# A change to a kernel

A Trainium2 kernel in raw Bass. Each change is traced through the code before it is run; then its result is given, and at the end why.

## The inputs

From the reference program:

~~~python
kernel_name = 'mk_flamingo_gated_d4_seqx_r8_4bab1d'
~~~

The reference program's inputs, by name, type and shape:

~~~text
x: float32 [16, 128, 128]
ctx_1024: float32 [16, 128, 128]
itok_SxS2_0_2016: int32 [128, 128]
g_xattn: float32 [4]
g_ffn: float32 [4]
L0_xattn_Wg: float32 [128, 8]
L0_xattn_bg: float32 [8]
L0_xattn_W1: float32 [8, 128, 512]
L0_xattn_b1: float32 [8, 512]
L0_xattn_W2: float32 [8, 512, 128]
L0_xattn_b2: float32 [8, 128]
L0_ffn_w1: float32 [512, 128]
L0_ffn_b1: float32 [512]
L0_ffn_w2: float32 [128, 512]
L0_ffn_b2: float32 [128]
L1_xattn_Wq: float32 [128, 128]
L1_xattn_Wk: float32 [128, 128]
L1_xattn_Wv: float32 [128, 128]
L1_xattn_Wo: float32 [128, 128]
L1_ffn_sel_w: float32 [1024, 128]
L1_ffn_sel_b: float32 [1024]
L1_ffn_comp_w: float32 [8, 128, 128]
L1_ffn_comp_b: float32 [8, 128]
L2_xattn_igate_w: float32 [8, 384]
L2_xattn_igate_b: float32 [8]
L2_xattn_fgate_w: float32 [8, 384]
L2_xattn_fgate_b: float32 [8]
L2_xattn_rpe: float32 [2017, 128]
L2_xattn_ln_w: float32 [128]
L2_xattn_ln_b: float32 [128]
L2_ffn_router_w: float32 [8, 128]
L2_ffn_w1: float32 [8, 128, 512]
L2_ffn_b1: float32 [8, 512]
L2_ffn_w2: float32 [8, 512, 128]
L2_ffn_b2: float32 [8, 128]
L3_xattn_Wq: float32 [128, 128]
L3_xattn_Wk: float32 [128, 128]
L3_xattn_Wv: float32 [128, 128]
L3_xattn_gru_wi: float32 [384, 128]
L3_xattn_gru_wh: float32 [384, 128]
L3_xattn_gru_bi: float32 [384]
L3_xattn_gru_bh: float32 [384]
L3_xattn_slot_norm_w: float32 [128]
L3_xattn_input_norm_w: float32 [128]
L3_ffn_W1: float32 [512, 128]
L3_ffn_b1: float32 [512]
L3_ffn_W2: float32 [128, 512]
L3_ffn_b2: float32 [128]
~~~

## The kernel

This version passes the check below. Parts that the changes do not touch are left out, as marked.

~~~python
import concourse.bass as bass
from concourse import mybir
from contextlib import ExitStack
B, S, D = 16, 128, 128
T = B * S
CW = 512
NCH = T // CW
BC = CW // S
E, F = 8, 512
FT = F // 128
NH1, HD1 = 16, D // 16
BLK, NBLK = 64, S // 64
NC = 8
NH2, HD2 = 8, D // 8
HALF = B // 2
CAP = int(S * 2.0 / E) + 1
ITERS = 3
LAYERS = 8
# ... lines 19 to 23 left out
COL_AT = {}
# ... lines 25 to 27 left out
def flamingo_kernel(nc, ins, out, stop=LAYERS):
    f32, bf16, f16, f8, i32 = (mybir.dt.float32, mybir.dt.bfloat16, mybir.dt.float16,
                               mybir.dt.float8e4, mybir.dt.int32)
    ALU, ACT, AX = mybir.AluOpType, mybir.ActivationFunctionType, mybir.AxisListType.X
    ADD, SUB, MUL, MAX, MIN = ALU.add, ALU.subtract, ALU.mult, ALU.max, ALU.min
    with ExitStack() as ctx:
        def sb(name, shape, dt=f32):
            return ctx.enter_context(nc.sbuf_tensor(name, shape, dt))
        def sem(name):
            return ctx.enter_context(nc.semaphore(name))
        xT = sb("xT", [D, T])
        nT = sb("nT", [D, T])
        cT = sb("cT", [D, T])
        big = sb("big", [128, 20480])
        wA = big[:, 0:2 * E * F]
# ... lines 43 to 53 stand in the diff
        idx = sb("idx", [128, S], i32)
        vx = sb("vx", [S, B * NH2 * (HD2 + 1)])
        y4 = sb("y4", [128, CW])
        small = sb("small", [128, 2048])
        identb = sb("identb", [128, 128], bf16)
        maskb = sb("maskb", [128, S], bf16)
        hm16b = sb("hm16b", [128, NH1], bf16)
        gkv = sb("gkv", [128, B * 2 * NH2])
        ones = sb("ones", [128, 128])
        eps5 = sb("eps5", [128, 1])
        eps6 = sb("eps6", [128, 1])
        one1 = sb("one1", [128, 1])
        gt = sb("gt", [128, LAYERS])
# ... lines 67 to 69 left out
        ps = ctx.enter_context(nc.psum_tensor("ps", [128, 8 * 512], f32))
        def bank(n, w=512):
            return ps[:, 512 * n:512 * n + w]
        def col(name, j=0):
            at = COL_AT[name][0] + j
            return wcols[:, at:at + 1]
        ident = consts[:, 0:128]
        tri = consts[:, 128:256]
        mean_w = consts[:, 256:384]
        maskneg = consts[:, 384:512]
        centre_w = consts[:, 512:640]
        hm16 = consts[:, 640:640 + NH1]
        hm8 = consts[:, 640 + NH1:640 + NH1 + NH2]
# ... lines 83 to 88 stand in the diff
        gru_w = wA[:, 3 * D:9 * D]
        l3f_w = wA[:, 9 * D:9 * D + 2 * F]
        tern = wA[:, 9 * D + 2 * F:9 * D + 3 * F].bitcast(f16)
        def cs(c):
            return slice(c * CW, (c + 1) * CW)
        def tok(b):
            return slice(b * S, (b + 1) * S)
        LOADS = {"const": 1, "cols": 3, "gate": 1, "ctx": 2, "l0f": 2, "l1x": 1, "l1f": 1, "l2x": 1, "l2f": 1, "l3": 3}
        LOADS.update({"x0": 1, "x1": 1})
        LOADS.update({"experts%d" % j: 8 if stop > 5 else 4 for j in range(E // 2)})
# ... lines 99 to 104 left out
        s_x = sem("x_updated")
        s_cen = sem("ln_centred")
        s_sq = sem("ln_squared")
        s_var = sem("ln_var")
        s_rstd = sem("ln_rstd")
        s_norm = sem("ln_normed")
# ... lines 111 to 115 left out
        def loaded(eng, k, n=None):
            eng.wait_ge(s_load[k], 16 * (n or LOADS[k]))
        block = ctx.enter_context(nc.Block())
        class Chain:
            def __init__(self, eng, s):
                self.eng, self.s, self.n = eng, s, 0
            def __call__(self, ins):
                self.n += 1
                ins.then_inc(self.s, 1)
                self.eng.wait_ge(self.s, self.n)
        def sems(layer, names):
            return {k: sem(layer + "_" + k) for k in names.split()}
# ... lines 128 to 134 stand in the diff
        M5 = sems("moe5", "logit exp_in exp score scT_ps sel sel_ps ntok_ps ntok onehot gval xg_ps xg xg_lo gT_ps gT "
                  "up act down y ytok_ps ytok out_ps")
        X6 = sems("slot", "csq pn side_ps side sq var rstd s_ps ein e attn "
                  "u_ps rinv u rz_ps g_ps rz t n slots")
        F7 = sems("ffn7", "sum thr tern up act lo lo_pool down")
        ORDER = [("cen", 0), ("cen", 1), ("var", 0), ("cen", 2), ("var", 1), ("cen", 3), ("var", 2), ("var", 3)]
        CEN = (4, 0, 0, 0, 4, 0, 3, 0)
        VAR = (2, 4, 6, 6, 0, 6, 0, 4)
        SPLIT = (0, 7)
        def pe_norm(te, i):
            if i == 0:
                loaded(te, "const")
            if i == 4:
                te.wait_ge(F3["best"], NC * NCH // 2)
                te.wait_ge(F3["cand"], NC * NCH // 2)
                te.wait_ge(X4["peT_act"], PG)
            for part, c in ORDER:
                n = NCH * i + c
                if part == "cen":
                    if i == 0:
                        loaded(te, "x1" if c else "x0")
                    else:
                        te.wait_ge(s_x, NCH * (i - 1) + c + 1)
                    te.matmul(bank(CEN[i] + c), centre_w, xT[:, cs(c)], start=True, stop=True).then_inc(s_cen, 1)
                else:
# ... lines 160 to 162 left out
                    te.matmul(bank(VAR[i] + c % 2), mean_w, nT[:, cs(c)], start=True, stop=True).then_inc(s_var, 1)
            te.wait_ge(s_norm, NCH * (i + 1))
        def act_norm(act, link, i):
            if i == 0:
                act.wait_ge(s_set, 4)
            for part, c in ORDER:
                n = NCH * i + c
                if part == "cen":
                    act.wait_ge(s_cen, n + 1)
                    act.activation(nT[:, cs(c)], bank(CEN[i] + c), ACT.Square).then_inc(s_sq, 1)
                else:
                    act.wait_ge(s_var, n + 1)
                    link(act.activation(nT[:, cs(c)], bank(VAR[i] + c % 2), ACT.Ln, bias=eps5[:]))
                    act.activation(nT[:, cs(c)], nT[:, cs(c)], ACT.Exp, scale=-0.5).then_inc(s_rstd, 1)
        def dve_norm(dve, i):
            for c in range(NCH):
                n = NCH * i + c
                dve.wait_ge(s_rstd, n + 1)
                dve.tensor_tensor(nT[:, cs(c)], bank(CEN[i] + c), nT[:, cs(c)], MUL).then_inc(s_norm, 1)
                if i in SPLIT:
                    m = NCH * SPLIT.index(i) + c
                    dve.wait_ge(s_norm, n + 1)
                    dve.tensor_copy(x16[:, c, 0, :], nT[:, cs(c)]).then_inc(s_hi, 1)
                    dve.wait_ge(s_hi, m + 1)
                    dve.tensor_tensor(x16[:, c, 1, :], nT[:, cs(c)], x16[:, c, 0, :], SUB).then_inc(s_lo, 1)
        W_UP = 64.0
# ... lines 189 to 193 left out
        PARTS = ((0, 0), (1, 0), (0, 1))
# ... lines 195 to 197 left out
        def sm(at, n=B * E):
            return small[:, at:at + n]
# ... lines 200 to 211 left out
        def dve_w_lo(dve, e):
            dve.wait_ge(M0["w_hi"], e + 1)
            dve.scalar_tensor_tensor(w16[:, e, 1, :], stage[:, e % 4, :], W_UP, w16[:, e, 0, :], MUL, SUB).then_inc(M0["w16"], 1)
# ... lines 215 to 220 left out
        def act_w_hi(act, e):
            loaded(act, "experts%d" % (e // 2), 4)
            act.activation(w16[:, e, 0, :], stage[:, e % 4, :], ACT.Copy, scale=W_UP).then_inc(M0["w_hi"], 1)
# ... lines 224 to 265 left out
        def pe_moe_out(te, c):
# ... lines 267 to 271 left out
            for t in range(BC):
                dst = bank(6)[:, t * S:(t + 1) * S]
# ... lines 274 to 276 left out
        def act_moe(act):
            act.wait_ge(M0["w_hi"], 1)
            act_w_hi(act, 1)
            for k in range(NCH * E):
                for f in range(FT):
# ... lines 282 to 288 left out
                    act.activation(h16[:, k % 2, 0, f, :], bank(f), ACT.Relu, bias=b, scale=1 / W_UP).then_inc(M0["act"], 1)
                if k + 2 < E:
                    act_w_hi(act, k + 2)
                if k == 0:
                    act.wait_ge(M0["exp_in"], 1)
                    act.activation(ex, ex, ACT.Exp).then_inc(M0["exp"], 1)
                if k % E == E // 2 + 1:
                    act.wait_ge(M0["combT_ps"], k // E + 1)
                    act.activation(combT[:, cs(k // E)], ps[0:E, 3584:4096], ACT.Copy).then_inc(M0["combT"], 1)
        def dve_moe_lo(dve, k):
            for f in range(FT):
                dve.wait_ge(M0["act"], FT * k + f + 1)
                dve.tensor_tensor(h16[:, k % 2, 1, f, :], h32[:, f, :], h16[:, k % 2, 0, f, :], SUB).then_inc(M0["lo"], 1)
        def dve_moe(dve):
            for k in range(NCH * E):
# ... lines 304 to 311 left out
                for t in range(BC):
                    y = bank(4 + k % 2)[:, t * D:(t + 1) * D]
                    w = comb_dn[:, c * BC + t, e:e + 1]
                    if e == 0:
                        ins_ = dve.tensor_scalar(acc[:, t, :], y, w, None, MUL)
                    else:
                        ins_ = dve.scalar_tensor_tensor(acc[:, t, :], y, w, acc[:, t, :], MUL, ADD)
                ins_.then_inc(M0["acc"], 1)
# ... lines 320 to 323 left out
        def dve_moe_out(dve, c):
            dve.wait_ge(M0["out_ps"], c + 1)
            dve.scalar_tensor_tensor(xT[:, cs(c)], bank(6), gt[:, 0:1], xT[:, cs(c)], MUL, ADD).then_inc(s_x, 1)
# ... lines 327 to 332 left out
        def dve_layer0(dve, link):
            loaded(dve, "cols")
            loaded(dve, "gate")
            dve.tensor_tensor(ctx_w[:, E:], gate_w[:, 2 * NH2:4 * NH2], gate_w[:, 4 * NH2:6 * NH2], ADD).then_inc(X4["ctx_w"], 1)
# ... lines 337 to 345 left out
            dve.tensor_tensor(gkv[:].rearrange("p (b g) -> p b g", b=B), ctx_ps[:, :, E:], gb, ADD).then_inc(X4["gkv"], 1)
            link(dve.tensor_reduce(red, lg, AX, MAX))
            dve.tensor_tensor(ex, lg, per_b(red), SUB).then_inc(M0["exp_in"], 1)
# ... lines 349 to 358 left out
            dve.wait_ge(M0["exp"], 1)
# ... lines 360 to 367 left out
        w2q = small[:, 0:FT * D // 4].bitcast(f8).rearrange("p (t d) -> p t d", t=FT)
        hq = work[:, 0:2 * FT * CW // 4].bitcast(f8).rearrange("p (r t n) -> p r t n", r=2, t=FT)
        o16 = work[:, 2048:2048 + CW].bitcast(f16).rearrange("p (r n) -> p r n", r=2)
        def pe_layer1(te):
            pe_norm(te, 1)
            loaded(te, "l0f")
            for c in range(NCH + 1):
                if c < NCH:
                    for f in range(FT):
                        if c:
# ... lines 378 to 383 stand in the diff
                    te.wait_ge(F1["act"], FT * (k + 1))
                    if k >= 2:
                        te.wait_ge(F1["o16"], k - 1)
                    for f in range(FT):
                        mm = te.matmul(bank(4 + k % 2), w2q[:, f, :], hq[:, k % 2, f, :],
                                       start=(f == 0), stop=(f == FT - 1))
                    mm.then_inc(F1["down"], 1)
        def act_layer1(act, link):
            act_norm(act, link, 1)
            loaded(act, "l0f")
            act.activation(w2q, l0f_w2.rearrange("p (t d) -> p t d", t=FT), ACT.Copy,
                           saturate=False).then_inc(F1["w2q"], 1)
            link(act.activation(bq16[:], col("l0f_b2"), ACT.Copy))
            link(act.activation(bq[:], bq16[:], ACT.Copy))
            for c in range(NCH + 1):
                if c < NCH:
                    for f in range(FT):
                        act.wait_ge(F1["up"], FT * c + f + 1)
                        if c >= 2:
# ... lines 403 to 408 stand in the diff
                    if k >= 2:
                        act.wait_ge(s_x, NCH + k - 1)
                    act.activation(o16[:, k % 2, :], bank(4 + k % 2), ACT.Identity, bias=bq[:]).then_inc(F1["o16"], 1)
# ... lines 412 to 615 stand in the diff
        best = work[:, 4096:4096 + CW2]
        take = work[:, 5120:5120 + 2 * CW2].bitcast(i32).rearrange("p (r n) -> p r n", r=2)
        def pe_layer3(te):
            pe_norm(te, 3)
            loaded(te, "l1f")
            for k in range(NC * NCH // 2):
                n = NC - 1 - k % NC
                for w, first_bank, done in ((n, 0, "sel"), (NC + n, 4, "comp")):
                    if done == "sel" and k >= 2:
# ... lines 625 to 627 left out
                    at = first_bank + (2 * (k % 2) if done == "sel" else 0)
# ... lines 629 to 635 left out
        def act_layer3(act, link):
            act_norm(act, link, 3)
            for k in range(NC * NCH // 2):
# ... lines 639 to 641 left out
                dst = val[:, k // NC, :] if k % NC == 0 else cand[:, k % 2, :]
                act.activation(dst, ps[:, 2048:2048 + CW2], ACT.Identity,
                               bias=col("l1f_comp_b", NC - 1 - k % NC)).then_inc(F3["cand"], 1)
                for r in range(2):
                    act.wait_ge(X4["peT_ps"], 2 * k + r + 1)
                    act.activation(*turned(k, r), ACT.Copy).then_inc(X4["peT_act"], 1)
        def dve_layer3(dve, link):
            dve_norm(dve, 3)
            for k in range(NC * NCH // 2):
# ... lines 651 to 656 left out
                if k % NC == 0:
                    dve.tensor_scalar(best, sel, b, None, ADD).then_inc(F3["best"], 1)
                    continue
                dve.scalar_tensor_tensor(take[:, k % 2, :], sel, b, best, ADD, ALU.is_ge).then_inc(F3["take"], 1)
                dve.scalar_tensor_tensor(best, sel, b, best, ADD, MAX).then_inc(F3["best"], 1)
# ... lines 662 to 664 left out
                if k % NC == NC - 1:
                    dve.wait_ge(F3["picked"], picks(k))
                    for r in range(2):
                        c = 2 * (k // NC) + r
                        dve.scalar_tensor_tensor(xT[:, cs(c)], v[:, r * CW:(r + 1) * CW], gt[:, 3:4], xT[:, cs(c)], MUL, ADD).then_inc(s_x, 1)
# ... lines 670 to 678 left out
        qblk = big[:, 0:B * S * NH2].rearrange("p (b v h) -> p b v h", b=B, v=S)
# ... lines 680 to 692 left out
        PER_STEP = 2
        IN_L0 = PER_STEP * NCH * E
        qhalf = big[:, 0:QR * NH2 // 2 * S].rearrange("p (r j v) -> p r j v", r=QR, j=NH2 // 2)
        def pool_gather(pool, v0, v1):
            for v in range(v0, v1):
                if v:
                    pool.wait_ge(s_gather, 16 * v)
                pool.indirect_dma_start(out=pe[:, v * D:(v + 1) * D], out_offset=None, in_=ins["rpe"],
                                        in_offset=bass.IndirectOffsetOnAxis(ap=idx[:, v:v + 1], axis=0)).then_inc(s_gather, 16)
        def pool_layer4(pool, link):
            pool.wait_ge(s_x, NCH)
            pool.memset(vx4[:, :, :, HD2:HW2], 1.0).then_inc(X4["ones"], 1)
        def pool_queries(pool):
            pool.wait_ge(s_norm, NCH * 5)
            for h in QBLK_POOL:
                pool.tensor_scalar(qblk[:, :, :, h].rearrange("p b v -> p (b v)"), nT[:], hm8[:, h:h + 1],
                                   None, MUL).then_inc(X4["qblk"], 1)
# ... lines 710 to 729 left out
        def pe_layer4(te):
# ... lines 731 to 758 left out
            for st in range(B + 4):
                if st < B:
# ... lines 761 to 764 left out
                    for j in range(2):
                        half = slice(64 * j, 64 * j + 64)
# ... lines 767 to 795 left out
        def act_layer4(act, link):
            act_norm(act, link, 4)
            act.wait_ge(s_norm, NCH * 5)
            for h in QBLK_ACT:
                act.activation(qblk[:, :, :, h].rearrange("p b v -> p (b v)"), nT[:], ACT.Copy,
                               scale=hm8[:, h:h + 1]).then_inc(X4["qblk"], 1)
# ... lines 802 to 809 left out
            for st in range(B + 4):
                if st < B:
                    if st >= 2:
                        act.wait_ge(X4["c"], st - 1)
                    for j in range(2):
                        act.wait_ge(X4["d_ps"], 2 * st + j + 1)
                        for h in range(4 * j, 4 * j + 4):
                            g = st * NH2 + h
                            ins_ = act.activation(dx[:, st % 2, h, :], bank(4 + j)[:, (h % 4) * S:(h % 4 + 1) * S], ACT.Exp,
# ... lines 819 to 830 left out
        def dve_layer4(dve, link):
# ... lines 832 to 843 left out
            for f in range(0, PG, 2):
# ... lines 845 to 851 left out
                if f == AT_CM - 4:
# ... lines 853 to 857 left out
                    for t in range(3):
                        src = crest if t else ncm
# ... lines 860 to 862 left out
                if f in (AT_CM + 2, AT_CM + 4, AT_CM + 6):
                    t = (f - AT_CM) // 2 - 1
                    ins_ = dve.tensor_tensor(cmblk[:, t, :, :], cmp3[:, t, :].unsqueeze(1).to_broadcast([128, NH2, S]),
# ... lines 866 to 874 left out
            for st in range(B + 4):
# ... lines 876 to 889 left out
                wide = [128, BC, NH2, HD2]
# ... lines 891 to 931 left out
        XG_END = 9 * D + 2 * F + E * EW
# ... lines 933 to 938 left out
        def parts5(e, j):
            at = big[:, XG_END + j * F:XG_END + (j + 1) * F] if e == 0 else loaded5(e - 1, j)
# ... lines 941 to 945 left out
        def pe_context(te, n0, n1):
            for n in range(n0, n1):
# ... lines 948 to 952 left out
                dst = bank(6 + n % 2)
# ... lines 954 to 966 left out
        def act_context(act, link, n0, n1):
            for n in range(n0, n1):
                stage, c = n // NCH, n % NCH
                act.wait_ge(X6["side_ps"], n + 1)
                src = bank(6 + n % 2)
                if stage == 0:
                    link(act.activation(kq[:, cs(c)], src, ACT.Ln, bias=eps6[:]))
                    ins_ = act.activation(kq[:, cs(c)], kq[:, cs(c)], ACT.Exp, scale=-0.5)
                elif stage == 1:
                    ins_ = act.activation(kq[:, cs(c)], src, ACT.Copy, scale=D ** -0.5)
                elif stage == 2:
                    ins_ = act.activation(kq[:, cs(c)], src, ACT.Copy, scale=col("slot_w"))
# ... lines 979 to 1079 left out
        def act_layer5(act, link):
# ... lines 1081 to 1094 left out
            for u in range(FT * E):
# ... lines 1096 to 1101 left out
                for dst in (h32_5[:, u % 3, :], h16_5[:, e % 2, 0, f, :]):
                    ins_ = act.activation(dst.rearrange("p (r n) -> p r n", r=2), pair(u % 3), ACT.Gelu,
# ... lines 1104 to 1112 left out
        def dve_gval(dve, c):
            wide = [128, BC * E, CAP]
# ... lines 1115 to 1118 left out
        def dve_layer5(dve, link):
# ... lines 1120 to 1123 left out
            dve.tensor_tensor(ex, pl, per_b(red), SUB).then_inc(M5["exp_in"], 1)
# ... lines 1125 to 1131 left out
            src, dst = scT, pick_a
            for r in range(CAP // 8):
                link(dve.max(top8, src))
                link(dve.match_replace(dst, top8, src, -1.0))
                src, dst = dst, (pick_b if dst is pick_a else pick_a)
            for r in range(CAP % 8):
# ... lines 1138 to 1140 left out
                src, dst = dst, src
# ... lines 1142 to 1146 left out
            wide = [128, BC * E, CAP]
# ... lines 1148 to 1163 left out
            for e in range(E + 1):
# ... lines 1165 to 1169 left out
                if e:
                    dve.wait_ge(M5["down"], e)
                    for r in range(2):
                        ins_ = dve.tensor_scalar(yT5[:, r * HALF:(r + 1) * HALF, e - 1, :],
# ... lines 1174 to 1298 left out
        def pool_layer7(pool, link):
            pool.wait_ge(F7["thr"], 2)
            for j in range(2):
# ... lines 1302 to 1304 left out
                ins_ = pool.tensor_tensor(t, w, t, SUB)
# ... lines 1306 to 1335 left out
        def act_layer7(act, link):
            act_norm(act, link, 7)
            for c in range(NCH):
                for f in range(FT):
# ... lines 1340 to 1344 left out
                    ins_ = act.activation(h32[:, f, :], bank(f), ACT.Gelu, bias=col("l3f_b1", f))
                    if f < FT // 2:
                        ins_ = act.activation(h16[:, c % 2, 0, f, :], bank(f), ACT.Gelu, bias=col("l3f_b1", f))
# ... lines 1348 to 1363 left out
        def _(sp):
            def load(k, dst, name, at=0):
                sp.dma_start(dst, ins[name][:, at:at + dst.shape[-1]]).then_inc(s_load[k], 16)
# ... lines 1367 to 1387 left out
            sp.wait_ge(s_x, NCH)
            load("l1f", l1f_w[:], "l1f_w")
            sp.dma_start(vx4[:, :, :, 0:HD2], ins["ctok"]).then_inc(s_load["l2x"], 16)
# ... lines 1391 to 1401 left out
            for c in range(NCH):
                sp.wait_ge(s_x, NCH * (stop - 1) + c + 1)
                sp.dma_start(out[:, cs(c)], xT[:, cs(c)]).then_inc(s_out, 16)
            sp.wait_ge(s_out, 16 * NCH)
        @block.gpsimd
        def _(pool):
# ... lines 1408 to 1424 left out
        def _(te):
# ... lines 1426 to 1428 left out
        def _(act):
            link = Chain(act, s_act)
            loaded(act, "cols")
            act.activation(gt[:], rows[:, 0:LAYERS], ACT.Tanh).then_inc(s_g, 1)
            act.preload_act_table_set(LN_EXP)
            act.activation(identb[:], ident, ACT.Copy).then_inc(s_g, 1)
            act.activation(maskb[:], maskneg, ACT.Copy).then_inc(s_g, 1)
            act.activation(hm16b[:], hm16, ACT.Copy).then_inc(s_g, 1)
# ... lines 1437 to 1439 left out
        def _(dve):
# ... lines 1441 to 1443 left out
def lay_out(i):
    import numpy as np
    a = {k: np.asarray(v) for k, v in i.items()}
    def two(x):
        return x.reshape(x.shape[0], -1)
# ... lines 1449 to 1452 left out
    cols = {"l0x_b1": tiles(a["L0_xattn_b1"]), "l0f_b1": tiles(a["L0_ffn_b1"]), "l0f_b2": a["L0_ffn_b2"][:, None],
            "l1f_sel_b": a["L1_ffn_sel_b"].reshape(D, NC), "l1f_comp_b": a["L1_ffn_comp_b"].T,
            "ln_w": a["L2_xattn_ln_w"][:, None], "ln_b": a["L2_xattn_ln_b"][:, None],
            "l2f_b1": tiles(a["L2_ffn_b1"]), "l2f_b2": a["L2_ffn_b2"].T, "gru_bi": tiles(a["L3_xattn_gru_bi"]), "gru_bh": tiles(a["L3_xattn_gru_bh"]),
            "slot_w": a["L3_xattn_slot_norm_w"][:, None], "input_w": a["L3_xattn_input_norm_w"][:, None],
            "l3f_b1": tiles(a["L3_ffn_b1"]), "l3f_b2": a["L3_ffn_b2"][:, None]}
    p = np.arange(128)
    consts = np.concatenate([
        np.eye(128), p[:, None] <= p[None, :], np.full((128, 128), 1.0 / D),
# ... lines 1462 to 1474 stand in the diff
        "idxT": a["itok_SxS2_0_2016"].T, "rpe": a["L2_xattn_rpe"],
        "wcols": cat([cols[n] for n, _ in COLS], axis=1), "consts": consts.astype(np.float32),
        "rows": np.broadcast_to(row, (128, row.size)),
# ... lines 1478 to 1484 stand in the diff
        "l3x_w": cat([a["L3_xattn_Wq"], a["L3_xattn_Wk"].T, a["L3_xattn_Wv"].T], axis=1),
        "gru_w": cat([a["L3_xattn_gru_wi"].T, a["L3_xattn_gru_wh"].T], axis=1),
        "l3f_w": cat([a["L3_ffn_W1"].T, two(a["L3_ffn_W2"].T.reshape(FT, 128, D).transpose(1, 0, 2))], axis=1),
    }
    return {k: np.ascontiguousarray(v) for k, v in arrays.items()}
def build(nc, arrays, stop=LAYERS):
    ins = {k: nc.dram_tensor("in_" + k, list(v.shape), mybir.dt.from_np(v.dtype), kind="ExternalInput").ap()
           for k, v in arrays.items()}
    out = nc.dram_tensor("out_xT", [D, T], mybir.dt.float32, kind="ExternalOutput").ap()
# ... lines 1494 to 1503 left out
~~~

## The check

Each version is built for the chip and then run in the instruction-level simulator with its race detector on. The run must end, and the outputs must be finite and agree with the reference within bounds. A version can fail by a data race, a semaphore race, a deadlock, NaN or inf, wrong values, a read of memory that it has not written, or a refusal by the build. The simulator fills memory that was never written with NaN and refuses most reads of bytes that still belong to an earlier tile.

## Change 1, to the kernel above

~~~diff
--- before.py
+++ after.py
@@ -43,11 +43,11 @@
         work = big[:, 2 * E * F:20480]
         pe = sb("pe", [128, S * D])
         wcols = sb("wcols", [128, NCOL])
-        consts = sb("consts", [128, 5 * 128 + NH1 + 2 * NH2 + CAP + NH2 // 2])
+        consts = sb("consts", [128, 5 * 128 + NH1 + 2 * NH2 + CAP + NH2 // 2 + 170])
         rows = sb("rows", [128, LAYERS + E + 2 * NH2])
         ctx_w = sb("ctx_w", [D, E + 2 * NH2])
         l0x_b2 = sb("l0x_b2", [E, D])
-        l1x_w = sb("l1x_w", [D, 4 * D])
+        l1x_w = sb("l1x_w", [D, 7 * D])
         l1f_w = sb("l1f_w", [D, 2 * NC * D])
         gate_w = sb("gate_w", [D, 3 * 2 * NH2])
         l2f_wr = sb("l2f_wr", [D, E])
@@ -83,6 +83,12 @@
         every8 = consts[:, 640 + NH1 + NH2:640 + NH1 + 2 * NH2]
         places = consts[:, 640 + NH1 + 2 * NH2:640 + NH1 + 2 * NH2 + CAP]
         hm4 = consts[:, 640 + NH1 + 2 * NH2 + CAP:640 + NH1 + 2 * NH2 + CAP + NH2 // 2]
+        at2 = 640 + NH1 + 2 * NH2 + CAP + NH2 // 2
+        head4 = consts[:, at2:at2 + 4]
+        minus4 = consts[:, at2 + 4:at2 + 8]
+        of_half = consts[:, at2 + 8:at2 + 10]
+        to_keys = consts[:, at2 + 10:at2 + 138]
+        sum_w = consts[:, at2 + 138:at2 + 170]
         l0f_w1 = work[:, 11264:11264 + F]
         l0f_w2 = work[:, 11776:11776 + F]
         l3x_w = wA[:, 0:3 * D]
@@ -128,7 +134,7 @@
         MOE = "w_hi w16 logit exp_in exp comb combT_ps combT up act lo down acc out_ps"
         M0 = sems("moe0", MOE)
         F1 = sems("ffn1", "w2q up act down o16")
-        A2 = sems("attn2", "vset k_ps v_ps k low v kblk s exp_in exp fill filled pv o")
+        A2 = sems("attn2", "proj_ps hi low v kblk qblk s mx mT mblk st exp pv on y_ps")
         F3 = sems("ffn3", "sel comp take best cand picked")
         X4 = sems("mlstm", "ctx_w gkv peT_ps peT_act gate_ps absf lnf logf csum_ps aT_ps a cm "
                   "cmT_ps mld emx ones qblk qhalf khop_ps khop_act khop_dve cmblk qk d_ps d c h_ps h vin rs hn ht_ps y")
@@ -378,6 +384,7 @@
                             te.wait_ge(F1["act"], FT * (c - 1) + f + 1)
                         te.matmul(bank(f), l0f_w1[:, f * 128:(f + 1) * 128], nT[:, cs(c)],
                                   start=True, stop=True).then_inc(F1["up"], 1)
+                    pe_keys(te, c)
                 if c:
                     k = c - 1
                     te.wait_ge(F1["w2q"], 1)
@@ -403,6 +410,8 @@
                             act.wait_ge(F1["down"], c - 1)
                         act.activation(hq[:, c % 2, f, :], bank(f), ACT.Relu, bias=col("l0f_b1", f),
                                        saturate=False).then_inc(F1["act"], 1)
+                    act.wait_ge(A2["proj_ps"], 2 * c + 1)
+                    act.activation(kT[:, 0, cs(c)], bank(6), ACT.Copy).then_inc(A2["hi"], 1)
                 if c:
                     k = c - 1
                     act.wait_ge(F1["down"], k + 1)
@@ -412,204 +421,220 @@
         def dve_layer1(dve, link):
             dve_norm(dve, 1)
             for c in range(NCH + 1):
+                if c < NCH:
+                    dve_keys(dve, c)
                 if c:
                     k = c - 1
                     dve.wait_ge(F1["o16"], c)
                     dve.scalar_tensor_tensor(xT[:, cs(k)], o16[:, k % 2, :], gt[:, 1:2], xT[:, cs(k)], MUL, ADD).then_inc(s_x, 1)
-        WEIGHT1 = 2.0
-        VW = 2 * (HD1 + 1)
-        vext = wA[:, 0:B * NH1 * VW].rearrange("p (b h w) -> p b h w", b=B, h=NH1)
-        kT = wA[:, B * NH1 * VW:B * NH1 * VW + T].bitcast(f16).rearrange("p (r n) -> p r n", r=2)
+        vext = wA[:, 0:B * NH1 * 2 * HD1].rearrange("p (b h w) -> p b h w", b=B, h=NH1)
+        kT = wA[:, B * NH1 * 2 * HD1:B * NH1 * 2 * HD1 + T].bitcast(f16).rearrange("p (r n) -> p r n", r=2)
         qT = nT[:].bitcast(f16).rearrange("p (c r n) -> p c r n", c=NCH, r=2)
-        kblk = work[:, 0:4096].bitcast(f16).rearrange("p (s r h k) -> p s r h k", s=2, r=2, h=NH1)
+        KS, QS = 3, 2
+        qblk1 = work[:, 0:1024].bitcast(f16).rearrange("p (s r j q) -> p s r j q", s=QS, r=2, j=4)
+        mblk = work[:, 1024:2048].rearrange("p (s j q) -> p s j q", s=2, j=4)
+        kblk = work[:, 2560:4096].bitcast(f16).rearrange("p (s r j k) -> p s r j k", s=KS, r=2, j=4)
+        pr = work[:, 4096:8192].rearrange("p (s t j q) -> p s t j q", s=2, t=4, j=4)
+        on = work[:, 8192:12288].rearrange("p (s j b q) -> p s j b q", s=2, j=4, b=BC)
+        mxp = sm(0, 256).rearrange("p (s t w) -> p s t w", s=2, t=4)
+        rsum = sm(512, 512)
         Q_SCALE = HD1 ** -0.5
-        pr = work[:, 4096:8192].rearrange("p (r h k) -> p r h k", r=2, h=NH1)
-        prT = work[:, 8192:12288].rearrange("p (r h q) -> p r h q", r=2, h=NH1)
-        mx = sm(0, NH1 * NBLK // 2)
-        rs = sm(32, NH1 * NBLK)
-        o_a = sm(64, 128).rearrange("p (h w) -> p h w", h=NH1)
-        o_b = sm(192, 128).rearrange("p (h w) -> p h w", h=NH1)
-        otok = sm(512, 512).rearrange("p (b d) -> p b d", b=BC)
-        oT = sm(1024, 512)
-        y2 = sm(1536, 512)
-        HH = NH1 // 2
-        STEPS = 2 * B
-        CS = 2 * BC
-        TURNS = []
-        for _t in range(STEPS + 5):
-            if _t == 0 or _t < STEPS - 1 and _t % CS == CS - 1:
-                TURNS.append((_t, ("q", (_t + 1) // CS)))
-            if 2 <= _t < STEPS + 2:
-                TURNS += [(_t, ("t", _t - 2, j)) for j in range(2)]
-            if _t >= CS + 3 and (_t - 3) % CS == 0:
-                TURNS.append((_t, ("o", (_t - 3) // CS - 1)))
-            if _t >= CS + 4 and (_t - 4) % CS == 0:
-                TURNS.append((_t, ("y", (_t - 4) // CS - 1)))
-        def fill_at(*what):
-            return [w for _, w in TURNS].index(what) + 1
+        def quad(t):
+            return slice(32 * t, 32 * t + 32)
+        def pe_keys(te, c):
+            if c == 0:
+                loaded(te, "l1x")
+            else:
+                te.wait_ge(A2["low"], c)
+                te.wait_ge(A2["v"], c)
+            te.matmul(bank(6), l1x_w[:, D:2 * D], cT[:, cs(c)], start=True, stop=True).then_inc(A2["proj_ps"], 1)
+            for t in range(BC):
+                mm = te.matmul(bank(7)[:, t * D:(t + 1) * D], cT[:, tok(c * BC + t)], l1x_w[:, 2 * D:3 * D], start=True, stop=True)
+            mm.then_inc(A2["proj_ps"], 1)
+        def dve_keys(dve, c):
+            dve.wait_ge(A2["hi"], c + 1)
+            dve.tensor_tensor(kT[:, 1, cs(c)], bank(6), kT[:, 0, cs(c)], SUB).then_inc(A2["low"], 1)
+            dve.wait_ge(A2["proj_ps"], 2 * c + 2)
+            wide = [128, BC * NH1, 2, HD1]
+            dve.tensor_tensor(vext[:, c * BC:(c + 1) * BC, :, :].rearrange("p b h (g w) -> p (b h) g w", g=2),
+                              bank(7).rearrange("p (n w) -> p n w", w=HD1).unsqueeze(2).to_broadcast(wide),
+                              of_half.unsqueeze(1).unsqueeze(3).to_broadcast(wide), MUL).then_inc(A2["v"], 1)
+        def pe_queries(te, c):
+            te.matmul(bank(1), l1x_w[:, 0:D], nT[:, cs(c)], start=True, stop=True).then_inc(A2["proj_ps"], 1)
+        def pe_scores(te, b, t, part):
+            p, r = PARTS[part]
+            return te.matmul(bank(t), qT[quad(t), b // BC, p, b % BC * S:(b % BC + 1) * S], kblk[quad(t), b % KS, r, :, :],
+                             start=(part == 0), stop=(part == 2))
+        def pe_turned(te, b, t, part):
+            if part == 3:
+                return te.matmul(bank(4 + t % 2), to_keys[quad(t), :], mblk[quad(t), b % 2, :, :], start=False, stop=True)
+            p, r = PARTS[part]
+            return te.matmul(bank(4 + t % 2), kT[quad(t), p, tok(b)], qblk1[quad(t), b % QS, r, :, :],
+                             start=(part == 0), stop=False)
+        def pe_maxima(te, b):
+            te.wait_ge(A2["mx"], 2 * b + 2)
+            te.transpose(bank(2)[:, 0:128], mxp[:, b % 2, :, :].rearrange("p t w -> p (t w)"), ident).then_inc(A2["mT"], 1)
+        def pe_values(te, b):
+            te.wait_ge(A2["exp"], 2 * b + 2)
+            if b:
+                te.wait_ge(A2["on"], b)
+            for j in range(4):
+                for t in range(4):
+                    te.matmul(bank(6)[32 * t:32 * t + 2 * HD1, j * S:(j + 1) * S], vext[:, b, 4 * t + j, :], pr[:, b % 2, t, j, :],
+                              start=True, stop=True)
+            for t in range(4):
+                mm = te.matmul(bank(7)[quad(t), :], sum_w, pr[:, b % 2, t, :, :], start=True, stop=True)
+            mm.then_inc(A2["pv"], 1)
+        def pe_project(te, c):
+            te.wait_ge(A2["on"], BC * (c + 1))
+            for j in range(4):
+                mm = te.matmul(bank(0), l1x_w[:, (3 + j) * D:(4 + j) * D], on[:, c % 2, j, :, :], start=(j == 0), stop=(j == 3))
+            mm.then_inc(A2["y_ps"], 1)
         def pe_layer2(te):
             pe_norm(te, 2)
-            loaded(te, "l1x")
-            for c in range(NCH):
-                te.matmul(bank(c), l1x_w[:, D:2 * D], cT[:, cs(c)], start=True, stop=True).then_inc(A2["k_ps"], 1)
+            pe_queries(te, 0)
+            te.wait_ge(A2["low"], NCH + 1)
+            te.wait_ge(A2["v"], NCH)
+            te.wait_ge(A2["kblk"], 1)
+            for u in range(2):
+                for part in range(3):
+                    for t in (2 * u, 2 * u + 1):
+                        mm = pe_scores(te, 0, t, part)
+                mm.then_inc(A2["s"], 1)
+            te.wait_ge(A2["kblk"], 2)
+            te.wait_ge(A2["mx"], 1)
+            for part in range(3):
+                for t in (0, 1):
+                    mm = pe_scores(te, 1, t, part)
+            mm.then_inc(A2["s"], 1)
+            pe_maxima(te, 0)
+            for b in range(B + 2):
+                if b + 2 < B and (b + 2) % BC == 0:
+                    te.wait_ge(A2["mx"], 2 * b + 3)
+                    pe_queries(te, (b + 2) // BC)
+                if b >= BC + 1 and (b - BC - 1) % BC == 0:
+                    if b + 1 < B:
+                        te.wait_ge(A2["mx"], 2 * b + 3)
+                    pe_project(te, (b - BC - 1) // BC)
+                if b < B:
+                    te.wait_ge(A2["mblk"], b + 1)
+                    te.wait_ge(A2["qblk"], b + 1)
+                    if b:
+                        te.wait_ge(A2["exp"], 2 * b)
+                    for part in range(4):
+                        for t in (0, 1):
+                            mm = pe_turned(te, b, t, part)
+                        if part == 3:
+                            mm.then_inc(A2["st"], 1)
+                        elif b + 1 < B:
+                            for t in (2, 3):
+                                mm = pe_scores(te, b + 1, t, part)
+                            if part == 2:
+                                mm.then_inc(A2["s"], 1)
+                if 1 <= b <= B:
+                    pe_values(te, b - 1)
+                if b + 1 < B:
+                    pe_maxima(te, b + 1)
+                if b < B:
+                    te.wait_ge(A2["exp"], 2 * b + 1)
+                    if b + 2 < B:
+                        te.wait_ge(A2["kblk"], b + 3)
+                        te.wait_ge(A2["mx"], 2 * b + 3)
+                        if (b + 2) % BC == 0:
+                            te.wait_ge(A2["low"], NCH + (b + 2) // BC + 1)
+                        if b >= BC + 1 and (b - BC - 1) % BC == 0:
+                            te.wait_ge(s_x, 2 * NCH + (b - BC - 1) // BC + 1)
+                    for part in range(4):
+                        for t in (2, 3):
+                            mm = pe_turned(te, b, t, part)
+                        if part == 3:
+                            mm.then_inc(A2["st"], 1)
+                        elif b + 2 < B:
+                            for t in (0, 1):
+                                mm = pe_scores(te, b + 2, t, part)
+                            if part == 2:
+                                mm.then_inc(A2["s"], 1)
+        def pool_spread(pool, dst, src):
+            wide = [128, 2, 4, S]
+            return pool.tensor_tensor(dst, src.unsqueeze(2).to_broadcast(wide),
+                                      head4.unsqueeze(1).unsqueeze(3).to_broadcast(wide), MUL)
+        def pool_keys(pool, b):
+            pool.wait_ge(A2["low"], b // BC + 1)
+            if b >= KS:
+                pool.wait_ge(A2["s"], 2 * (b - KS) + 2)
+            pool_spread(pool, kblk[:, b % KS, :, :, :], kT[:, :, tok(b)]).then_inc(A2["kblk"], 1)
+        def pool_layer2(pool, link):
+            for b in range(KS - 1):
+                pool_keys(pool, b)
             for b in range(B):
-                mm = te.matmul(bank(4 + b // BC)[:, (b % BC) * D:(b % BC + 1) * D], cT[:, tok(b)],
-                               l1x_w[:, 2 * D:3 * D], start=True, stop=True)
-                if b % BC == BC - 1:
-                    mm.then_inc(A2["v_ps"], 1)
-            te.wait_ge(A2["low"], NCH)
-            te.wait_ge(A2["v"], 2 * NCH)
-            def fill(*what):
-                n = fill_at(*what) - 1
-                if n >= 2:
-                    te.wait_ge(A2["filled"], n - 1)
-                    last = TURNS[n - 2][1]
-                    if last[0] == "q":
-                        te.wait_ge(A2["low"], NCH + last[1] + 1)
-                return bank(4 + n % 2)
-            for t in range(STEPS + 5):
-                if t < STEPS:
-                    b, j = t // 2, t % 2
-                    if (t, ("q", (t + 1) // CS)) in TURNS:
-                        c = (t + 1) // CS
-                        te.matmul(fill("q", c), l1x_w[:, 0:D], nT[:, cs(c)], start=True, stop=True).then_inc(A2["fill"], 1)
-                    if t % CS == 0:
-                        te.wait_ge(A2["low"], NCH + t // CS + 1)
-                    if b:
-                        te.wait_ge(A2["kblk"], b)
-                    if t >= 2:
-                        te.wait_ge(A2["exp_in"], t - 1)
-                    for n in range(2):
-                        for i, (p, r) in enumerate(PARTS):
-                            mm = te.matmul(bank(2 * j + n), qT[:, b // BC, p, b % BC * S:(b % BC + 1) * S],
-                                           kblk[:, b % 2, r, HH * j + 4 * n:HH * j + 4 * n + 4, :], start=(i == 0), stop=(i == 2))
-                    mm.then_inc(A2["s"], 1)
-                if 2 <= t < STEPS + 2:
-                    u = t - 2
-                    a, j = u // 2, u % 2
-                    te.wait_ge(A2["exp"], u + 1)
-                    for n in range(2):
-                        dst = fill("t", u, n)
-                        for h in range(4):
-                            mm = te.transpose(dst[:, h * S:(h + 1) * S], pr[:, a % 2, HH * j + 4 * n + h, :], ident)
-                        mm.then_inc(A2["fill"], 1)
-                if t >= CS + 3 and (t - 3) % CS == 0:
-                    c = (t - 3) // CS - 1
-                    te.wait_ge(A2["o"], BC * (c + 1))
-                    dst = fill("o", c)
-                    for n in range(BC):
-                        mm = te.transpose(dst[:, n * S:(n + 1) * S], otok[:, n, :], ident)
-                    mm.then_inc(A2["fill"], 1)
-                if t >= CS + 4 and (t - 4) % CS == 0:
-                    c = (t - 4) // CS - 1
-                    te.wait_ge(A2["filled"], fill_at("o", c))
-                    te.matmul(fill("y", c), l1x_w[:, 3 * D:4 * D], oT, start=True, stop=True).then_inc(A2["fill"], 1)
-                if 3 <= t < STEPS + 3:
-                    u = t - 3
-                    a, j = u // 2, u % 2
-                    te.wait_ge(A2["filled"], fill_at("t", u, 1))
-                    if a >= 2 and j == 0:
-                        te.wait_ge(A2["o"], a - 1)
-                    for h in range(HH * j, HH * (j + 1)):
-                        mm = te.matmul(bank(6 + a % 2)[:, h * VW:(h + 1) * VW], prT[:, a % 2, h, :], vext[:, a, h, :],
-                                       start=True, stop=True)
-                    if j:
-                        mm.then_inc(A2["pv"], 1)
-        def pool_layer2(pool, link):
-            pool.wait_ge(s_x, NCH)
-            link(pool.memset(wA[:, 0:B * NH1 * VW], 0.0))
-            link(pool.memset(vext[0:64, :, :, HD1:HD1 + 1], 1.0))
-            pool.memset(vext[64:128, :, :, VW - 1:VW], 1.0).then_inc(A2["vset"], 1)
-            for b in range(1, B):
-                pool.wait_ge(A2["low"], b // BC + 1)
-                if b >= 2:
-                    pool.wait_ge(A2["s"], 2 * (b - 1))
-                spread_keys(pool, b).then_inc(A2["kblk"], 1)
+                if b:
+                    v = IN_L0 + 2 * (b - 1)
+                    pool_gather(pool, v, v + 1)
+                if b + KS - 1 < B:
+                    pool_keys(pool, b + KS - 1)
+                if b:
+                    pool_gather(pool, v + 1, v + 2)
+                pool.wait_ge(A2["low"], NCH + b // BC + 1)
+                if b >= QS:
+                    pool.wait_ge(A2["st"], 2 * (b - QS) + 2)
+                pool_spread(pool, qblk1[:, b % QS, :, :, :],
+                            qT[:, b // BC, :, b % BC * S:(b % BC + 1) * S]).then_inc(A2["qblk"], 1)
             pool_gather(pool, IN_L0 + 2 * (B - 1), S)
-        def spread_keys(eng, b):
-            for r in range(2):
-                if b:
-                    v = IN_L0 + 2 * (b - 1) + r
-                    pool_gather(eng, v, v + 1)
-                ins_ = eng.tensor_tensor(kblk[:, b % 2, r, :, :], kT[:, r, tok(b)].unsqueeze(1).to_broadcast([128, NH1, S]),
-                                         hm16.unsqueeze(2).to_broadcast([128, NH1, S]), MUL)
-            return ins_
+        def act_queries(act, c):
+            act.wait_ge(A2["proj_ps"], 2 * NCH + c + 1)
+            act.activation(qT[:, c, 0, :], bank(1), ACT.Copy, scale=Q_SCALE).then_inc(A2["hi"], 1)
         def act_layer2(act, link):
             act_norm(act, link, 2)
-            act.wait_ge(A2["vset"], 1)
-            for c in range(NCH):
-                act.wait_ge(A2["k_ps"], c + 1)
-                act.activation(kT[:, 0, cs(c)], bank(c), ACT.Copy).then_inc(A2["k"], 1)
-            for c in range(NCH):
-                act.wait_ge(A2["v_ps"], c + 1)
-                for half in range(2):
-                    p = slice(64 * half, 64 * half + 64)
-                    act.activation(vext[p, c * BC:(c + 1) * BC, :, half * (HD1 + 1):half * (HD1 + 1) + HD1],
-                                   bank(4 + c)[p, :].rearrange("p (b h w) -> p b h w", b=BC, h=NH1),
-                                   ACT.Copy).then_inc(A2["v"], 1)
-            for t in range(STEPS + 5):
-                for n, (at, what) in enumerate(TURNS):
-                    if at != t:
-                        continue
-                    act.wait_ge(A2["fill"], n + 1)
-                    src = bank(4 + n % 2)
-                    if what[0] == "q":
-                        ins_ = act.activation(qT[:, what[1], 0, :], src, ACT.Copy, scale=Q_SCALE)
-                    elif what[0] == "t":
-                        a, h = (t - 2) // 2, HH * (t % 2) + 4 * what[2]
-                        if a >= 2:
-                            act.wait_ge(A2["pv"], a - 1)
-                        ins_ = act.activation(prT[:, a % 2, h:h + 4, :], src.rearrange("p (h q) -> p h q", h=4), ACT.Copy)
-                    elif what[0] == "o":
-                        ins_ = act.activation(oT, src, ACT.Copy)
-                    else:
-                        if what[1]:
-                            act.wait_ge(s_x, 2 * NCH + what[1])
-                        ins_ = act.activation(y2, src, ACT.Copy, scale=gt[:, 2:3])
-                    ins_.then_inc(A2["filled"], 1)
-                if t < STEPS:
-                    b, hs_ = t // 2, slice(HH * (t % 2), HH * (t % 2 + 1))
-                    act.wait_ge(A2["exp_in"], t + 1)
-                    act.activation(pr[:, b % 2, hs_, :], pr[:, b % 2, hs_, :], ACT.Exp).then_inc(A2["exp"], 1)
+            act_queries(act, 0)
+            for b in range(B):
+                if b + 2 < B and (b + 2) % BC == 0:
+                    act_queries(act, (b + 2) // BC)
+                if b >= 2:
+                    act.wait_ge(A2["pv"], b - 1)
+                for u in range(2):
+                    act.wait_ge(A2["st"], 2 * b + u + 1)
+                    act.activation(pr[:, b % 2, 2 * u:2 * u + 2, :, :].rearrange("p t j q -> p (t j q)"), ps[:, 2048:3072],
+                                   ACT.Exp).then_inc(A2["exp"], 1)
+        def dve_queries(dve, c):
+            dve.wait_ge(A2["hi"], NCH + c + 1)
+            dve.scalar_tensor_tensor(qT[:, c, 1, :], bank(1), Q_SCALE, qT[:, c, 0, :], MUL, SUB).then_inc(A2["low"], 1)
+        def dve_reduce(dve, b, u):
+            dve.wait_ge(A2["s"], 2 * b + u + 1)
+            dve.tensor_reduce(mxp[:, b % 2, 2 * u:2 * u + 2, 0:8],
+                              ps[:, 1024 * u:1024 * (u + 1)].rearrange("p (t g k) -> p t g k", t=2, k=BLK),
+                              AX, MAX).then_inc(A2["mx"], 1)
+        def dve_maxima(dve, b):
+            dve.wait_ge(A2["mT"], b + 1)
+            dve.tensor_tensor(mblk[:, b % 2, :, :], bank(2)[:, 0:128].unsqueeze(1).to_broadcast([128, 4, S]),
+                              minus4.unsqueeze(2).to_broadcast([128, 4, S]), MUL).then_inc(A2["mblk"], 1)
         def dve_layer2(dve, link):
             dve_norm(dve, 2)
-            for c in range(NCH):
-                dve.wait_ge(A2["k"], c + 1)
-                dve.tensor_tensor(kT[:, 1, cs(c)], bank(c), kT[:, 0, cs(c)], SUB).then_inc(A2["low"], 1)
-            dve.wait_ge(A2["low"], 1)
-            spread_keys(dve, 0)
-            for t in range(STEPS + 6):
-                if (t, ("q", (t + 1) // CS)) in TURNS:
-                    c, n = (t + 1) // CS, fill_at("q", (t + 1) // CS)
-                    dve.wait_ge(A2["filled"], n)
-                    dve.scalar_tensor_tensor(qT[:, c, 1, :], bank(4 + (n - 1) % 2), Q_SCALE, qT[:, c, 0, :], MUL, SUB).then_inc(A2["low"], 1)
-                if t < STEPS:
-                    b, j = t // 2, t % 2
-                    hs_ = slice(HH * j, HH * (j + 1))
-                    dve.wait_ge(A2["s"], t + 1)
-                    sc = ps[:, 1024 * j:1024 * (j + 1)].rearrange("p (g k) -> p g k", k=BLK)
-                    link(dve.tensor_reduce(mx, sc, AX, MAX))
-                    if b >= 2:
-                        dve.wait_ge(A2["fill"], fill_at("t", t - 4, 1))
-                    dve.tensor_tensor(pr[:, b % 2, hs_, :].rearrange("p h (g k) -> p (h g) k", k=BLK), sc,
-                                      mx.unsqueeze(2).to_broadcast([128, HH * NBLK, BLK]), SUB).then_inc(A2["exp_in"], 1)
-                    dve.wait_ge(A2["exp_in"], t + 1)
-                if 4 <= t < STEPS + 4 and t % 2 == 0:
-                    a = (t - 4) // 2
+            dve.wait_ge(s_norm, 3 * NCH)
+            link(dve.memset(mxp, 0.0))
+            dve.memset(bank(6), 0.0)
+            dve_queries(dve, 0)
+            dve_reduce(dve, 0, 0)
+            dve_reduce(dve, 0, 1)
+            dve_reduce(dve, 1, 0)
+            dve_maxima(dve, 0)
+            for b in range(B + 2):
+                if b + 2 < B and (b + 2) % BC == 0:
+                    dve_queries(dve, (b + 2) // BC)
+                if b >= BC + 1 and (b - BC - 1) % BC == 0:
+                    c = (b - BC - 1) // BC
+                    dve.wait_ge(A2["y_ps"], c + 1)
+                    dve.scalar_tensor_tensor(xT[:, cs(c)], bank(0), gt[:, 2:3], xT[:, cs(c)], MUL, ADD).then_inc(s_x, 1)
+                if b + 1 < B:
+                    dve_reduce(dve, b + 1, 1)
+                    dve_maxima(dve, b + 1)
+                if 1 <= b <= B:
+                    a = b - 1
                     dve.wait_ge(A2["pv"], a + 1)
-                    if a % BC == 0 and a:
-                        dve.wait_ge(A2["fill"], fill_at("o", a // BC - 1))
-                    pv = bank(6 + a % 2, NH1 * VW).rearrange("p (h g w) -> p h g w", h=NH1, g=NBLK)
-                    rs2 = rs.rearrange("p (h g) -> p h g", g=NBLK)
-                    link(dve.reciprocal(rs2, pv[:, :, :, HD1]))
-                    dve.tensor_tensor(o_a, pv[:, :, 0, 0:HD1], rs2[:, :, 0:1].to_broadcast([128, NH1, HD1]), MUL)
-                    link(dve.scalar_tensor_tensor(o_b, pv[:, :, 1, 0:HD1], WEIGHT1,
-                                                  rs2[:, :, 1:2].to_broadcast([128, NH1, HD1]), MUL, MUL))
-                    dve.tensor_tensor(otok[:, a % BC, :].rearrange("p (h w) -> p h w", h=NH1), o_a, o_b, ADD).then_inc(A2["o"], 1)
-                if t >= CS + 5 and (t - 5) % CS == 0:
-                    c = (t - 5) // CS - 1
-                    dve.wait_ge(A2["filled"], fill_at("y", c))
-                    dve.tensor_tensor(xT[:, cs(c)], xT[:, cs(c)], y2, ADD).then_inc(s_x, 1)
+                    link(dve.reciprocal(rsum, bank(7)))
+                    dve.tensor_tensor(on[:, a // BC % 2, :, a % BC, :], bank(6).rearrange("p (j q) -> p j q", j=4),
+                                      rsum.rearrange("p (j q) -> p j q", j=4), MUL).then_inc(A2["on"], 1)
+                if b + 2 < B:
+                    dve_reduce(dve, b + 2, 0)
         CW2 = 2 * CW
         val = work[:, 0:2 * CW2].rearrange("p (r n) -> p r n", r=2)
         cand = work[:, 2048:2048 + 2 * CW2].rearrange("p (r n) -> p r n", r=2)
@@ -1462,13 +1487,23 @@
         np.where(p[:, None] > p[None, :], NEG, 0.0), np.eye(128) - 1.0 / D,
         p[:, None] // HD1 == np.arange(NH1)[None, :], p[:, None] // HD2 == np.arange(NH2)[None, :],
         p[:, None] % NH2 == np.arange(NH2)[None, :], np.broadcast_to(np.arange(1, CAP + 1), (128, CAP)),
-        p[:, None] // HD2 % (NH2 // 2) == np.arange(NH2 // 2)[None, :]], axis=1)
+        p[:, None] // HD2 % (NH2 // 2) == np.arange(NH2 // 2)[None, :],
+        p[:, None] // HD1 % 4 == np.arange(4)[None, :],
+        np.where((p[:, None] % 32 < 8) & (p[:, None] % 32 // 2 == np.arange(4)[None, :]), -1.0, 0.0),
+        p[:, None] // BLK == np.arange(2)[None, :],
+        (p[:, None] % 32 < 8) & (p[:, None] % 2 == p[None, :] // BLK),
+        np.where(np.arange(32)[None, :] < HD1, p[:, None] < BLK,
+                 np.where(np.arange(32)[None, :] < 2 * HD1, 0.5 * (p[:, None] >= BLK), 1.0))], axis=1)
     gates = np.stack([a["g_xattn"], a["g_ffn"]], 1).reshape(-1)
     row = np.concatenate([gates, a["L0_xattn_bg"], a["L2_xattn_igate_b"], a["L2_xattn_fgate_b"]])
     sel = a["L1_ffn_sel_w"].reshape(D, NC, D).transpose(2, 1, 0)
     comp = a["L1_ffn_comp_w"].transpose(2, 0, 1)
     gate = np.concatenate([a["L2_xattn_igate_w"], a["L2_xattn_fgate_w"]]).reshape(2 * NH2, 3, D).transpose(2, 1, 0)
     cat = np.concatenate
+    wo_rows = np.zeros((4, 32, 4, D), np.float32)
+    wo_heads = a["L1_xattn_Wo"].T.reshape(4, 4, HD1, D).transpose(0, 2, 1, 3)
+    wo_rows[:, 0:HD1], wo_rows[:, HD1:2 * HD1] = wo_heads, wo_heads
+    wo_rows = wo_rows.reshape(128, 4, D)
     arrays = {
         "xT": a["x"].reshape(T, D).T, "cT": a["ctx_1024"].reshape(T, D).T,
         "ctok": a["ctx_1024"].transpose(1, 0, 2).reshape(S, B, NH2, HD2),
@@ -1478,7 +1513,7 @@
         "l0x_wg": a["L0_xattn_Wg"], "l0x_b2": a["L0_xattn_b2"],
         "l0x_w1": two(a["L0_xattn_W1"].transpose(1, 0, 2)), "l0x_w2": w2(a["L0_xattn_W2"]),
         "l0f_w1": a["L0_ffn_w1"].T, "l0f_w2": two(a["L0_ffn_w2"].T.reshape(FT, 128, D).transpose(1, 0, 2)),
-        "l1x_w": cat([a["L1_xattn_" + n].T for n in ("Wq", "Wk", "Wv", "Wo")], axis=1),
+        "l1x_w": cat([a["L1_xattn_" + n].T for n in ("Wq", "Wk", "Wv")] + [two(wo_rows)], axis=1),
         "l1f_w": cat([two(sel), two(comp)], axis=1), "gate_w": two(gate),
         "l2f_wr": a["L2_ffn_router_w"].T,
         "l2f_w1": two(a["L2_ffn_w1"].transpose(1, 0, 2)), "l2f_w2": w2(a["L2_ffn_w2"]),
~~~

### Trace

1. The hunks, in order.
 - Allocations: `consts` +170 columns, `l1x_w` 4D to 7D.
 - Views `head4`, `minus4`, `of_half`, `to_keys`, `sum_w`: 4+4+2+128+32 = 170 columns.
 - `A2` gets new semaphore names.
 - Layer 1: `pe_keys`, `act ... kT[:, 0, cs(c)]`, `dve_keys` are woven in, on banks 6 and 7.
 - Layer 2 is rewritten: scores in banks 0-3, maxima transposed in bank 2, transposed scores in 4 and 5, values in 6, sums in 7, queries in bank 1, projection in bank 0. Pool builds `kblk` and `qblk1`.
 - Host: five constant blocks, and `wo_rows` inside `l1x_w`.

2. Space. The printed tensors, in bytes per partition: xT, nT, cT 24576; big 81920; pe 65536; consts 879·4 = 3516; l1x_w 3584; l1f_w 8192; vx 8704; small 8192; y4 2048; gkv 1024; l0x_b2, idx, ones 1536; wcols, by the listed columns, 108·4 = 432; rows, ctx_w, gate_w, l2f_wr 448; identb, maskb, hm16b 544; eps and gt 44. The sum is 210296 against about 212800. Lines 67 to 69 are not shown, so the exact total cannot be formed; about 2500 bytes remain for them.

3. Views. `vext` is 16·16·16 = 4096 floats and `kT` ends at 6144 of wA's 8192. `kblk` has 3·2·4·128 = 3072 f16 in 1536 floats. `o16` ends at work 2560, exactly where `kblk` begins, so Pool filling `kblk` during layer 1 does not touch it. `qblk1` lies over `hq`, but its first write waits `A2["low"]` at NCH+1, which follows norm 2 and so all layer 1 matmuls.

4. Arithmetic. `mxp` column w = 2j+g; `minus4` picks p%32//2 == j and `to_keys` picks p%2 == key//64, so part 3 adds minus the right maximum. Columns 8-31 of `mxp` are zeroed by the memset. `sum_w` gives 0.5 times the second half's sum, hence the old `WEIGHT1 = 2.0` after the reciprocal; its columns 16-31 sum every key, so no division by zero. Rows 16-31 of each quadrant of bank 6 come from `dve.memset(bank(6), 0.0)`, and `wo_rows` is zero there. Values agree with the old formula.

5. Layer 2, first trips. The prologue leaves s=3 after `mx` 1. `pe_maxima(0)` waits mx 2, so bank 2 has been reduced. Trip b=0 waits mblk 1, so DVE has read the maxima before scores(1, t=2) overwrite bank 2; s becomes 4. `pe_maxima(1)` waits mx 4, which `dve_reduce(1,1)` supplies. The second half waits exp 1, kblk 3, mx 3; then s=5, st=2. Trip b=1 waits mblk 2, qblk 2, exp 2, then values(0) gives pv=1.

6. Is there a cycle at a query trip? b=2: PE waits mx 7, given by `dve_reduce(3,0)` at the end of DVE's b=1; it writes bank 1; ACT waits proj_ps 10, DVE waits hi 6 and gives low 6; PE's second half waits low 6. All go forward. Pool's keys(b+2) needs s 2b and qblk(b) needs st 2b-2, both earlier. No deadlock there.

7. Projection: at b=5 PE waits on 4 and mx 13, writes bank 0; scores(7, t=0) wait s_x 9. At b=13 the wait is mx 29; at b=17 on 16 and y_ps 4. `on` slot 0 is written again at b=9, after DVE waited y_ps 1 at b=5. `pr` reuse waits pv b-1. Those slots hold.

8. Row tiles: t=0 and t=2 both use bank 4, but the wait on exp 2b+1 stands between them; t=0 and t=1 run in different banks. The values use the full 128 rows and different column tiles. The Trainium skill says different row tiles may not write one bank together; that never occurs here.

9. Layer 1's banks 6 and 7 on entry: `pe_norm(te, 1)` waits s_x through chunk 3, after DVE's last read of bank 6 in `dve_moe_out`. Between chunks, `te.wait_ge(A2["low"], c)` and `te.wait_ge(A2["v"], c)` protect the reads of chunk c-1.

10. And on exit, after chunk 3? Norm 2 has `VAR = (2, 4, 6, ...)`, so its first "var" matmul writes bank(6). The last DVE read of bank 6 in layer 1 is `dve.tensor_tensor(kT[:, 1, cs(c)], bank(6), ...)` for c=3, giving low 4. PE waits low 4 nowhere in layer 1: `pe_keys(3)` waits low 3, and `te.wait_ge(A2["low"], NCH + 1)` comes only after `pe_norm(te, 2)`.

11. Does s_x order it? DVE's c=2 pass does keys(2), then k=1, s_x=6. The c=3 pass does keys(3), then s_x=7. PE's ORDER is cen 0 (s_x 5), cen 1 (s_x 6), var 0, cen 2 (s_x 7). So var 0 writes bank 6 needing only s_x 6, one increment before keys(3).

12. Does ACT order it? Var 0 must follow ACT's Square of chunk 0 (s_sq; lines 160 to 162 are left out, in a function shared by all layers). ACT reaches it after hi 4 and the o16 of k=3, whose wait is `s_x, NCH + k - 1` = 6. Neither waits for keys(3). DVE's read starts after hi 4, and nothing carries its end back to PE or ACT. Old code had no DVE read of bank 6 in layer 1.

13. Bank 7 differs: var 1 follows cen 2, hence s_x 7, and DVE issued both keys(3) reads before that in its FIFO. Only bank 6 is open. The Trainium skill says a TensorE write against a VectorE read on one bank and quadrant is a collision unless guarded by a semaphore.

14. In time, DVE's read likely ends long before var 0, since the last down matmul, o16 and Square lie between, so the values would probably be right; but no printed line orders the pair. The layer 2 loop shows no other fault. The forecast is a data race on bank 6, between the low-part subtraction of key chunk 3 and norm 2's first variance matmul.

Verdict before the run: it fails with a data race (chance of passing: 24 in 100).

### Result

The version failed with a data race.

~~~text
PsumBankConflict: PSUM bank conflict (core 0): PE WRITE(ps) and the earlier DVE READ(ps) both use PSUM bank 6, partitions 0-31, and nothing orders them: the earlier instruction is DVE instruction #329 and engine PE is only synchronized with DVE instructions through #328.
Prior Instruction I-8813 : DVE TensorTensor wait:S[attn2_hi]>=4 out=[dt.float16@big_set+11776:[[40960, 128], [1, 512]]] in=[dt.float32@ps_set+3072:[[4096, 128], [1, 512]], dt.float16@big_set+9728:[[40960, 128], [1, 512]]] op=AluOpType.subtract  update:S[attn2_low]++1
Current Instruction I-3258 :  PE Matmult wait:S[ln_squared]>=9 out=[dt.float32@ps_set+3072:[[4096, 128], [1, 512]]] in=[dt.float32@nT_set:[[2048, 128], [1, 512]], dt.float32@consts_set+256:[[879, 128], [1, 128]]] start_tensor_calc=True stop_tensor_calc=True tile_size=(128, 128) tile_position=(0, 0)  update:S[ln_var]++1
~~~

## Trying a fix

Steps 10 to 12 found it: the message's DVE subtract, waiting `attn2_hi` >= 4, is `dve_keys` for chunk 3, and the PE Matmult updating `ln_var` is norm 2's `var` 0. PE, synchronized through DVE #328, lacks #329. It needs `low` at NCH first.

~~~diff
--- before.py
+++ after.py
@@ -492,4 +492,5 @@
             mm.then_inc(A2["y_ps"], 1)
         def pe_layer2(te):
+            te.wait_ge(A2["low"], NCH)
             pe_norm(te, 2)
             pe_queries(te, 0)
~~~

Count 4 of `low` is the end of the reported read, so every norm 2 write to bank 6 now follows it. DVE reaches that increment after ACT's hi 4, which needs only PE's already issued matmuls, so no cycle forms. Bank 7 keeps its order through s_x 7. The fifth `low` increment comes later on the same engine. The remaining risk is a layer 2 fault or a value bound that this stop hid. Chance of passing: 82 in 100.

The patched version failed with a data race.

~~~text
PsumBankConflict: PSUM bank conflict (core 0): DVE READ(ps) and the earlier PE WRITE(ps) both use PSUM bank 0, partitions 0-31, and nothing orders them: the earlier instruction is PE instruction #2865 and engine DVE is only synchronized with PE instructions through #2864. Two engines may not access one 2048-byte PSUM bank within the same 32-partition quadrant at the same time, reads included and whether or not their bytes overlap (here partitions 0-127 on PE and 0-127 on DVE): the bank is one single-ported RAM per partition and the hardware does not arbitrate. On trn2 the NEFF runs to completion and NRT reports TRAINIUM_NC_ERROR_TYPE_PSUM_COLLISION (NRT_EXEC_COMPLETED_WITH_ERR, code 1004), a colliding read can return corrupted data and a colliding Activation or DVE write is mostly dropped; measured for every pairing of a PE write, an Activation read or write and a DVE read or write in one block, clean across quadrants and across banks. Order the two with a semaphore wait, or put them on different banks. (neuron-cc's scheduler fences such pairs, in a pass concourse does not run; Tile 
~~~

### A second try, on top of the first

The bank 6 fault is gone; the message, cut at its end, shows another that it hid. At b=17 `pe_project` for chunk 3 writes bank 0 and its last matmul gives y_ps 4. DVE waits that count, so it knows PE through #2864, then reads bank 0 and gives s_x 12. PE's next matmul, #2865, is norm 3's `cen` 0 into bank 0, as CEN[3] is 0, and it waits only s_x 9. The change's `dve.scalar_tensor_tensor(xT[:, cs(c)], bank(0), ...)` set it off; before, ACT took the projection from bank 4 or 5. PE must wait for s_x 12. The other banks are already guarded on this exit: bank 1 and bank 3 by mx 32, bank 2 by mblk 16, bank 6 and bank 7 by on 16.

~~~diff
--- before.py
+++ after.py
@@ -643,4 +643,5 @@
         take = work[:, 5120:5120 + 2 * CW2].bitcast(i32).rearrange("p (r n) -> p r n", r=2)
         def pe_layer3(te):
+            te.wait_ge(s_x, 3 * NCH)
             pe_norm(te, 3)
             loaded(te, "l1f")
~~~

s_x 12 is the increment of the very read that conflicts, so `cen` 0 follows it. DVE needs only y_ps 4 for it, which PE gives before the new wait, so there is no cycle. The waits inside norm 3, from 9 to 12, are then already met. What remains is a fault in the later layers over reused `work` or `small`, or a value bound; neither is visible in the printed lines. Chance of passing: 86 in 100.

The patched version passed the check.

The run confirms both cures: no conflict remains, and the outputs agree with the reference; it was not run on a chip. The second try rests on the PE block, which is left out, calling `pe_layer3` right after `pe_layer2`, and on a message cut before it names its instructions; the pass with the `s_x` wait bears the reading out. All of the change stays. The first wait also holds back `cen` 0 and 1 of norm 2, which do not touch bank 6; it could stand before `var` 0 inside `pe_norm`. The second gives up the overlap of norm 3's first `cen` matmuls with DVE's last update of `xT` in layer 2.

## Why change 1 failed

The deciding rule is on the Trainium skill's PSUM page: two engines on one bank and quadrant need a semaphore, even when the values would survive, since the chip does not arbitrate. Before the change, the last PSUM reads at both layer exits were ACT's, of bank 4 or 5, which the next norm does not write. At the first, the matmuls and ACT steps between make a meeting unlikely on a chip; at the second, no PE work stands between the two writes, so `cen` 0 can also replace the projection before DVE reads it.

The trace in hindsight. The forecast was right. Steps 10 to 12 decided it: low 4 unwaited, `s_x` 6 one increment short, no path through ACT.

Step 14 is false: "The layer 2 loop shows no other fault". At b=17 the `s_x` wait in the second half is skipped because `if b < B` fails, so the guard that step 7 cites for b=5 has no counterpart after the last projection. The run of the first try showed that race, and the patched version orders it. Step 2's space doubt, left open over unprinted lines, closes: the build went through.

To carry over. When a change gives an engine a new access to a PSUM bank, find the accesses by other engines to the same bank and quadrant before and after it, past the end of the layer too, and check that semaphore waits, direct or through other engines, order each pair.
